# A change to a kernel

A Trainium2 kernel in Tile. Each change is traced through the code before it is run; then its result is given, and at the end why.

## The kernel

This version passes the check below. Parts that the changes do not touch are left out, as marked.

~~~python
from contextlib import ExitStack
import concourse.bass as bass
import concourse.tile as tile
from concourse import mybir
from concourse._compat import with_exitstack
F32 = mybir.dt.float32
AF = mybir.ActivationFunctionType
ALU = mybir.AluOpType
AX = mybir.AxisListType
PSUM = bass.MemoryType.PSUM
DRAM = bass.MemoryType.DRAM
H = W = 56
L = H * W
C = 192
CP = 96
D1 = 576
CH = 448
NCH = L // CH
TT = 112
WS, SHIFT, NH, HD = 7, 3, 6, 32
PT_ = WS * 2 * WS
DI, NS, R = 384, 16, 12
ND = DI // 128
NG = 2
NP = NS // NG
SLAB, SLAB_F = 10048, 2688
PACE = 0.95
@with_exitstack
def model(ctx: ExitStack, tc: tile.TileContext, a: dict, out: bass.AP):
    nc = tc.nc
    B = out.shape[0]
    const = ctx.enter_context(tc.tile_pool(name="const", bufs=1))
    dram = ctx.enter_context(tc.tile_pool(name="dram", bufs=1, space=DRAM))
    def load_const(pool, name, eng=None):
        t = pool.tile(list(a[name].shape), F32, name=name + "_sb")
        (eng or nc.sync).dma_start(out=t, in_=a[name])
        return t
    ident = load_const(const, "ident")
    gmat = load_const(const, "gmat")
    eps5 = const.tile([128, 1], F32, name="eps5")
    nc.vector.memset(eps5, 1e-5)
    stats0 = const.tile([CP, B, 2, 2], F32, name="stats0")
    ext = [dram.tile([D1, TT], F32, name=f"ext{i}") for i in range(2)]
    qv_d = [dram.tile([L, D1], F32, name=f"qv{b}") for b in range(B)]
    o_d = [[dram.tile([L, D1], F32, name=f"o{i}_{b}") for b in range(B)] for i in range(2)]
    x1_d, x2_d, x3_d = ([dram.tile([C, L], F32, name=f"x{i}_{b}") for b in range(B)] for i in (1, 2, 3))
    z_d = [dram.tile([128, ND, L], F32, name=f"z{b}") for b in range(B)]
    xc_d, bc_d = (
        [[dram.tile(shape, F32, name=f"{n}{o}_{b}") for b in range(B)] for o in range(2)]
        for n, shape in (("xc", [128, ND, L]), ("bc", [64, L]))
    )
    dl_d = [[dram.tile([128, ND, L], F32, name=f"dl{s}_{b}") for b in range(B)] for s in range(4)]
    bmask_d = dram.tile([PT_, 4, 6, PT_], F32, name="bmask_d")
    dg2_d = dram.tile([CP, 2, 9, CP], F32, name="dg2_d")
    dg3_d = dram.tile([128, ND, 9, 128], F32, name="dg3_d")
    def blocks(ap):
        return ap.rearrange("(k p) l -> p k l", p=CP)
    def group_stats(x, sp, ps, mean_out, rstd_out):
        st = sp.tile([CP, 2, NCH, 6], F32, name="gn_st")
        mv = sp.tile([CP, 2, 2], F32, name="gn_mv")
# ... lines 61 to 64 left out
        pm = ps.tile([128, 512], F32, name="ps_gn", tag="ps")
        nc.tensor.matmul(pm[:CP, 0:2], gmat, mv[:, :, 0], start=True, stop=True)
        nc.vector.tensor_copy(mean_out, pm[:CP, 0:2])
        dm = sp.tile([CP, 2], F32, name="gn_dm")
# ... lines 69 to 71 left out
        pv = ps.tile([128, 512], F32, name="ps_gn", tag="ps")
        nc.tensor.matmul(pv[:CP, 0:2], gmat, dm, start=True, stop=True)
        sd = sp.tile([CP, 2], F32, name="gn_sd")
        nc.scalar.activation(sd, pv[:CP, 0:2], AF.Sqrt, bias=eps5[:CP])
        nc.vector.reciprocal(rstd_out, sd)
    def normalize(dst, src, mean, rstd):
        nc.vector.tensor_scalar(dst, src, mean, rstd, ALU.subtract, ALU.mult)
    with tc.tile_pool(name="rpe", bufs=2) as rp, tc.tile_pool(name="rpe_ps", bufs=2, space=PSUM) as rps:
        pos = load_const(rp, "pos")
        slope = load_const(rp, "slope")
        nc.vector.tensor_scalar(slope, slope, 0.0, 1.0, ALU.max, ALU.min)
        nc.vector.tensor_scalar(slope, slope, 1.0 - 0.95, 0.95, ALU.mult, ALU.add)
        zeros = rp.tile([CP, W - 1], F32, name="zeros")
        nc.vector.memset(zeros, 0.0)
        decay = rp.tile([CP, 6, TT], F32, name="decay")
        nc.vector.memset(decay, 1.0)
        for c in range(6):
            nc.vector.tensor_tensor_scan(
# ... lines 90 to 93 left out
                ALU.mult,
                ALU.add,
            )
            nc.vector.tensor_copy(decay[:, c, 0 : W - 1], decay[:, c, 2 * W - 2 : W - 1 : -1])
        for i in range(2):
# ... lines 99 to 101 left out
            h = rp.tile([32, TT], F32, name="rpe_h")
            nc.vector.tensor_scalar(h, pos, w0, b0, ALU.mult, ALU.add)
            nc.vector.tensor_scalar_max(h, h, 0.0)
            for j in range(3):
                ph = rps.tile([128, 512], F32, name="ps_rpe")
                nc.tensor.matmul(ph[:32, :TT], ws[:, j, :], h, start=True, stop=True)
                h = rp.tile([32, TT], F32, name="rpe_h")
                nc.vector.tensor_scalar(h, ph[:32, :TT], bs[:, j : j + 1], 0.0, ALU.add, ALU.max)
            ea = rp.tile([CP, 6, TT], F32, name="rpe_ea")
            for c in range(6):
                pa = rps.tile([128, 512], F32, name="ps_rpe")
# ... lines 113 to 117 left out
    with (
        tc.tile_pool(name="qv_w", bufs=1) as wp,
        tc.tile_pool(name="qv", bufs=2) as sp,
        tc.tile_pool(name="qv_ps", bufs=2, space=PSUM) as ps,
        tc.tile_pool(name="qv_ps4", bufs=6, space=PSUM) as ps4,
    ):
        wqv = wp.tile([CP + 1, 2, 2 * D1], F32, name="wqv")
        nc.sync.dma_start(out=wqv[:CP, 0, :], in_=a["wqv"][0:CP])
        nc.sync.dma_start(out=wqv[:, 1, :], in_=a["wqv"][CP : 2 * CP + 1])
        for b in range(B):
            x = sp.tile([CP, 2, L], F32, name="x0")
            nc.sync.dma_start(out=x, in_=blocks(a["x"][b]))
            group_stats(x, sp, ps, stats0[:, b, :, 0], stats0[:, b, :, 1])
            xn = sp.tile([CP + 1, 2, L], F32, name="xn0")
# ... lines 132 to 134 left out
            for g in range(NCH):
                qv = sp.tile([TT, 4, D1], F32, name="qv")
                for t in range(4):
                    tok = slice((4 * g + t) * TT, (4 * g + t + 1) * TT)
                    sl = sp.tile([TT, 2 * D1], F32, name="sl", bufs=3)
                    for n in range(3):
                        pq = ps4.tile([TT, 384], F32, name="ps_qv")
# ... lines 142 to 149 left out
    NB = min(4, B)
    TC = 24
    G = NB * (H // 2)
    with (
        tc.tile_pool(name="tz", bufs=3) as sp,
        tc.tile_pool(name="tz_t", bufs=1) as tp,
        tc.tile_pool(name="tz_ps", bufs=8, space=PSUM) as ps,
    ):
        tm = [tp.tile([TT, TC, TT], F32, name=f"tm{i}") for i in range(3)]
# ... lines 159 to 161 left out
        for b0 in range(0, B, NB):
            for ax in range(2):
                def view(d, half, c0):
                    if ax == 0:
                        v = d.rearrange("(h w u) c -> u h w c", h=H, u=2)
                        return v[half, :, :, c0 : c0 + CP]
                    v = d.rearrange("(h u w) c -> u w h c", u=2, w=W)
                    return v[half, :, :, c0 : c0 + CP]
                for c0 in range(0, D1, CP):
                    x = sp.tile([TT, G, CP], F32, name="tzx")
# ... lines 172 to 177 left out
                    for c1 in range(0, CP, TC):
# ... lines 179 to 186 left out
                        for c2 in range(0, TC, 4):
                            po = ps.tile([TT, 4, G], F32, name="ps_tz")
                            for c in range(4):
                                nc.tensor.matmul(
                                    po[:, c, :], t[:, c2 + c, :], x[:, :, c1 + c2 + c], start=True, stop=True
                                )
                            cs = slice(c1 + c2, c1 + c2 + 4)
                            copy = nc.vector.tensor_copy if (c2 // 4) % 2 else nc.scalar.copy
                            copy(
                                x[:, :, cs].rearrange("p (b g) c -> p b g c", b=NB)[:, :, ::-1, :],
                                po.rearrange("p c (b g) -> p b g c", b=NB),
                            )
                    for b in range(NB):
                        for u in range(2):
                            nc.gpsimd.dma_start(
                                out=view(o_d[ax][b0 + b], 1 - u, c0),
                                in_=x[u * W : (u + 1) * W, b * 28 : (b + 1) * 28, :],
                            )
    with (
        tc.tile_pool(name="w", bufs=1) as wp,
        tc.tile_pool(name="sc", bufs=2) as sp,
        tc.tile_pool(name="bc", bufs=NP) as bcp,
        tc.tile_pool(name="ps_a", bufs=2, space=PSUM) as psa,
        tc.tile_pool(name="ps_y", bufs=1, space=PSUM) as psy,
        tc.tile_pool(name="ps", bufs=2, space=PSUM) as ps,
    ):
        p_b, o_b, qkv_b, pr_b = (load_const(wp, n) for n in ("p_b", "o_b", "qkv_b", "pr_b"))
        cb2, cb3, dt_b = (load_const(wp, n) for n in ("cb2", "cb3", "dt_b"))
        ln_g, ln_b, w_out, w_dt = (load_const(wp, n) for n in ("ln_g", "ln_b", "w_out", "w_dt"))
        negA = load_const(wp, "A_logs")
        nc.scalar.activation(negA, negA, AF.Exp)
        nc.vector.tensor_scalar_mul(negA, negA, -1.0)
        Dsum = wp.tile([128, ND], F32, name="Dsum")
        ones = wp.tile([128, 128], F32, name="ones")
        nc.vector.memset(ones, 1.0 / DI)
        zero2 = wp.tile([128, NG], F32, name="zero2")
        nc.vector.memset(zero2, 0.0)
        fold = wp.tile([128, 64], F32, name="fold")
        for r in (0, 64):
            nc.vector.tensor_copy(fold[r : r + 64, :], ident[r : r + 64, r : r + 64])
        ysum = wp.tile([128, ND, L], F32, name="ysum")
        slab = wp.tile([128, SLAB], F32, name="slab")
        slab_f = wp.tile([128, SLAB_F], F32, name="slab_f")
        def carve(base, parts, *shapes):
            views, at = [], 0
            for shape in shapes:
                n = 1
                for m in shape:
                    n *= m
                v = base[:parts, at : at + n]
                if len(shape) > 1:
                    names = [f"a{i}" for i in range(len(shape))]
                    v = v.rearrange(
                        f"p ({' '.join(names)}) -> p {' '.join(names)}", **dict(zip(names[1:], shape[1:]))
                    )
                views.append(v)
                at += n
            assert at <= base.shape[1], (at, base.shape)
            return views
        def bank():
            return ps.tile([128, 512], F32, name="ps_f")
        Ds = carve(slab, 128, (ND, 4))[0]
        nc.sync.dma_start(out=Ds, in_=a["Ds"])
        nc.vector.tensor_reduce(Dsum, Ds, axis=AX.X, op=ALU.add)
        bias, bmask, masks = carve(slab, PT_, (NH, WS, 2, WS), (4, 6, PT_), (4, PT_))
        nc.sync.dma_start(out=masks, in_=a["masks"])
        nc.gpsimd.memset(bias, 0.0)
        for i in range(WS):
            for u in range(2):
# ... lines 256 to 278 left out
        st = wp.tile([CP, 2, NCH, 6], F32, name="gn_st")
        mv = wp.tile([CP, 2, 2], F32, name="gn_mv")
        dm = wp.tile([CP, 2], F32, name="gn_dm")
        mr = wp.tile([CP, 2, 2], F32, name="gn_mr")
        nb = wp.tile([128, 8], F32, name="nb")
        vb = wp.tile([CP, 2], F32, name="vb")
        mxs = wp.tile([PT_, 2, 6], F32, name="mxs")
        def group_norm(n):
            for k in range(2):
                nc.vector.bn_aggr(out=mv[:, k, :], in_=st[:, k, :n].rearrange("p j s -> p (j s)"))
            p = bank()
            nc.tensor.matmul(p[:CP, 0:2], gmat, mv[:, :, 0], start=True, stop=True)
            yield 1, 0
            nc.vector.tensor_copy(mr[:, :, 0], p[:CP, 0:2])
# ... lines 293 to 296 left out
            p = bank()
            nc.tensor.matmul(p[:CP, 0:2], gmat, dm, start=True, stop=True)
            yield 1, 0
            nc.scalar.activation(mr[:, :, 1], p[:CP, 0:2], AF.Ln, bias=eps5[:CP])
            nc.scalar.activation(mr[:, :, 1], mr[:, :, 1], AF.Exp, scale=-0.5)
            yield 0, 0
        def absorb(w, stats, bias_in, bias_out, rows, cols, c0=0):
# ... lines 304 to 316 left out
            yield 1, 0
            if bias_in is None:
                nc.scalar.activation(bias_out, p[:rows, :cols], AF.Copy, scale=-1.0)
            else:
                nc.vector.tensor_sub(bias_out, bias_in, p[:rows, :cols])
            yield 0, 0
        def gate(b):
# ... lines 324 to 327 left out
            def load_x(j):
                nc.sync.dma_start(out=x[:, j % 2], in_=blocks(a["x"][b])[:, :, j * CH : (j + 1) * CH])
            def load_ot(n):
                j, c = divmod(n, 3)
                for i in range(2):
                    nc.sync.dma_start(
                        out=ot[:, n % 2, i],
                        in_=o_d[i][b][j * CH : (j + 1) * CH, c * C : (c + 1) * C].rearrange(
                            "(t p) c -> p t c", p=TT
                        ),
                    )
# ... lines 339 to 342 left out
            for j in range(NCH):
# ... lines 344 to 346 left out
                for c in range(6):
                    yield 0, 1
                    p = bank()
                    for k in range(2):
                        nc.tensor.matmul(
                            p[:CP, :CH], w_p[:, k, c * CP : (c + 1) * CP], x[:, j % 2, k, :], start=k == 0, stop=k == 1
                        )
                    yield 1, 0
                    nc.scalar.activation(s[:, c, :], p[:CP, :CH], AF.Identity, bias=nb[:CP, c : c + 1])
                nc.scalar.activation(s, s, AF.Silu)
                for c in range(6):
                    n = 3 * j + c // 2
                    if c % 2 == 0 and n + 1 < 3 * NCH:
                        load_ot(n + 1)
                    yield 0, 1
                    p = bank()
                    for t in range(4):
                        for i in range(2):
                            nc.tensor.matmul(
                                p[:CP, t * TT : (t + 1) * TT],
# ... lines 367 to 373 left out
                for m in range(2):
# ... lines 375 to 381 left out
                    xm = x[:, j % 2, m, :]
                    nc.vector.scalar_tensor_tensor(xm, p[:CP, :CH], o_b[:, m : m + 1], xm, ALU.add, ALU.add)
                    nc.vector.bn_stats(out=st[:, m, j, :], in_=xm)
                nc.sync.dma_start(out=blocks(x1_d[b])[:, :, tok], in_=x[:, j % 2])
            yield 0, 0
            yield from group_norm(NCH)
        def attention(b):
# ... lines 389 to 408 left out
            def rows(wh):
                r0 = wh * WS + SHIFT
                return [(0, WS, r0)] if r0 + WS <= H else [(0, H - r0, r0), (H - r0, WS, 0)]
            def image(d, k, i0, i1, h0):
                return d[k * CP : (k + 1) * CP, h0 * W : (h0 + i1 - i0) * W].rearrange("p (h w) -> p h w", w=W)
            def load_x(wh):
                for i0, i1, h0 in rows(wh):
                    for k in range(2):
                        nc.sync.dma_start(out=xs[:, wh % 2, k, i0:i1, :W], in_=image(x1_d[b], k, i0, i1, h0))
            load_x(0)
            yield 0, 0
# ... lines 420 to 433 left out
            for wh in range(H // WS):
# ... lines 435 to 458 left out
                for q in range(4):
                    kind = 2 * (wh == 7) + (q == 3)
                    def scores(p, hh, t):
                        row = slice(hh * HD, (hh + 1) * HD)
                        nc.tensor.matmul(
                            p[:PT_, t * PT_ : (t + 1) * PT_], qk[row, t, q, :], qk[row, 2 + t, q, :], start=True, stop=True
                        )
                    def biased(p, hh):
                        nc.vector.scalar_tensor_tensor(
                            S[:, 2 * hh : 2 * hh + 2, :],
                            p[:PT_, : 2 * PT_].rearrange("p (t m) -> p t m", t=2),
                            HD**-0.5,
                            bmask[:, kind, 2 * hh : 2 * hh + 2, :],
                            ALU.mult,
                            ALU.add,
                        )
                    yield 0, 2
# ... lines 476 to 485 left out
                        scores(p, 2, t)
                    pv = p[:PT_, 2 * PT_ : 2 * PT_ + C]
                    for k in range(2):
                        nc.tensor.matmul(pv, xw[:, k, q, :], w_qkv[:, k, 2 * C :], start=k == 0, stop=k == 1)
                    yield 1, 0
                    nc.scalar.copy(v, pv)
                    biased(p, 2)
                    mx, sm = mxs[:, 0], mxs[:, 1]
                    nc.vector.tensor_reduce(mx, S, axis=AX.X, op=ALU.max, negate=True)
                    yield 0, 0
                    for e in range(6):
                        nc.scalar.activation(
                            S[:, e, :], S[:, e, :], AF.Exp, bias=mx[:, e : e + 1], accum_out=sm[:, e : e + 1]
                        )
                    nc.vector.reciprocal(sm, sm)
                    yield 0, 0
                    for e in range(6):
                        nc.scalar.activation(S[:, e, :], S[:, e, :], AF.Copy, scale=sm[:, e : e + 1])
                    for g in range(2):
                        yield 0, 1
                        p = bank()
                        for e in range(3):
                            nc.tensor.transpose(
                                p[:PT_, e * PT_ : (e + 1) * PT_], S[:, 3 * g + e, :], ident[:PT_, :PT_]
                            )
                        yield 1, 0
                        nc.scalar.copy(
                            ST[:, 3 * g : 3 * g + 3, :].rearrange("p a m -> p (a m)"), p[:PT_, : 3 * PT_]
# ... lines 514 to 516 left out
                    for t in range(2):
                        for hh in range(3):
                            h = 3 * t + hh
                            nc.tensor.matmul(
                                p[hh * HD : (hh + 1) * HD, t * PT_ : (t + 1) * PT_],
                                v[:, h * HD : (h + 1) * HD],
                                ST[:, 2 * hh + t, :],
                                start=True,
                                stop=True,
                            )
                    yield 1, 0
                    nc.scalar.copy(oT[:, :, q, :], p[:CP, : 2 * PT_].rearrange("p (t m) -> p t m", t=2))
                for m in range(2):
# ... lines 530 to 541 left out
                    for cd, cs in ((slice(0, W - SHIFT), slice(SHIFT, W)), (slice(W - SHIFT, W), slice(0, SHIFT))):
                        nc.vector.scalar_tensor_tensor(
                            x[:, m, :, cs], pi[:, :, cd], vb[:, m : m + 1], x[:, m, :, cs], ALU.add, ALU.add
                        )
                for i0, i1, h0 in rows(wh):
                    for k in range(2):
                        nc.sync.dma_start(out=image(x2_d[b], k, i0, i1, h0), in_=x[:, k, i0:i1, :W])
            yield 0, 0
        def conv2(b):
            dg, xh, xp, xo = carve(slab, CP, (2, 9, CP), (2, 2, 10, W), (2, 2, 10, W + 2), (2, 2, CH))
            nc.sync.dma_start(out=dg, in_=dg2_d)
            def span(j):
                return max(8 * j - 1, 0), min(8 * j + 9, H)
            def load_x(j):
                r0, r1 = span(j)
                at = r0 - (8 * j - 1)
                for k in range(2):
                    nc.sync.dma_start(
                        out=xh[:, j % 2, k, at : at + r1 - r0, :],
                        in_=x2_d[b][k * CP : (k + 1) * CP, r0 * W : r1 * W].rearrange("p (h w) -> p h w", w=W),
                    )
# ... lines 563 to 573 left out
            for j in range(NCH):
# ... lines 575 to 577 left out
                if j + 1 < NCH:
                    load_x(j + 1)
                else:
                    nc.scalar.activation(xp[:, u, :, 9, :], ident[:CP, : 2 * W + 4].rearrange("p (k w) -> p k w", k=2), AF.Copy, scale=0.0)
                for k in range(2):
# ... lines 583 to 590 left out
                for k in range(2):
# ... lines 592 to 604 left out
                    nc.vector.scalar_tensor_tensor(
# ... lines 606 to 608 left out
                        xh[:, u, k, 1:9, :].rearrange("p h w -> p (h w)"),
                        ALU.add,
                        ALU.add,
                    )
                    nc.vector.bn_stats(out=st[:, k, j, :], in_=xo[:, u, k, :])
# ... lines 614 to 616 left out
        def inner(b):
# ... lines 618 to 620 left out
            for d in range(ND):
# ... lines 622 to 624 left out
                def load_x(j):
                    nc.sync.dma_start(out=x[:, j % 2], in_=blocks(x3_d[b])[:, :, j * CH : (j + 1) * CH])
# ... lines 627 to 631 left out
                for j in range(NCH):
                    if j + 1 < NCH:
                        load_x(j + 1)
                    for u in range(2):
# ... lines 636 to 642 left out
                        if u:
                            nc.scalar.activation(zt[:, j % 2, :], p[:, :CH], AF.Identity, bias=nb[:, 1:2])
                            nc.sync.dma_start(out=z_d[b][:, d, j * CH : (j + 1) * CH], in_=zt[:, j % 2, :])
                        else:
                            nc.scalar.activation(
                                xp[:, 8 * j + 1 : 8 * j + 9, 1 : W + 1],
# ... lines 649 to 662 left out
                            xp[:, 8 * j + dy : 8 * j + dy + 8, dx : dx + W],
                            start=t == 0,
                            stop=t == 8,
                        )
                        if t in (4, 8):
                            yield 1, 0
                    nc.scalar.activation(
                        xc[:, j * CH : (j + 1) * CH], p[:, :CH], AF.Identity, bias=cb3[:, d : d + 1]
                    )
                yield 0, 0
                nc.scalar.activation(xc, xc, AF.Silu)
                nc.sync.dma_start(out=xc_d[0][b][:, d, :], in_=xc)
                xT = xp.rearrange("p h w -> p (h w)")[:, :L]
                for j in range(NCH):
                    if j % 2 == 0:
                        yield 0, 0
                    nc.scalar.copy(
                        xT.rearrange("p (w h) -> p h w", h=H)[:, 8 * j : 8 * j + 8, :],
                        xc[:, j * CH : (j + 1) * CH].rearrange("p (h w) -> p h w", w=W),
                    )
                nc.sync.dma_start(out=xc_d[1][b][:, d, :], in_=xT)
                yield 0, 0
        def steps(b):
            w_x, xc, rc, dl = carve(slab, 128, (2, ND, 128), (2, ND, CH), (2, CH), (2, ND, CH))
            nc.sync.dma_start(out=w_x, in_=a["w_x"])
            todo = [(o, j) for o in range(2) for j in range(NCH)]
            def load_x(n):
                o, j = todo[n]
                nc.sync.dma_start(out=xc[:, n % 2], in_=xc_d[o][b][:, :, j * CH : (j + 1) * CH])
            load_x(0)
            yield 0, 0
            for n, (o, j) in enumerate(todo):
                tok = slice(j * CH, (j + 1) * CH)
                if n + 1 < len(todo):
                    load_x(n + 1)
                yield 0, 1
# ... lines 699 to 704 left out
                for d in range(ND):
                    yield 0, 2
                    held = []
                    for s in range(2):
                        row = slice(32 * s, 32 * s + R)
                        held.append(bank())
                        nc.tensor.matmul(
                            held[s][:, :CH], w_dt[row, o, d * 128 : (d + 1) * 128], rc[row, n % 2, :], start=True, stop=True
                        )
                    yield 2, 0
                    for s in range(2):
                        nc.scalar.activation(
                            dl[:, s, d, :], held[s][:, :CH], AF.Identity, bias=dt_b[:, 2 * o + s, d : d + 1]
                        )
                for s in range(2):
                    nc.scalar.activation(dl[:, s], dl[:, s], AF.Softplus)
                    nc.sync.dma_start(out=dl_d[2 * o + s][b][:, :, tok], in_=dl[:, s])
            yield 0, 0
        def front(b):
            yield from gate(b)
            yield from attention(b)
            yield from conv2(b)
            yield from inner(b)
            yield from steps(b)
        def finish(b, j):
            yc, sq, rs, x3 = carve(slab_f, 128, (ND, CH), (ND, CH // 2), (CH // 2,), (2, CH // 2))
            x3 = x3[:CP]
            n = CH // 2
            def mean(p, src, n):
                for d in range(ND):
                    nc.tensor.matmul(p[:, :n], ones, src[:, d, :], start=d == 0, stop=d == ND - 1)
            y = ysum[:, :, j * CH : (j + 1) * CH]
            yield 0, 1
            p = bank()
            mean(p, y, CH)
            yield 1, 0
            nc.vector.tensor_sub(yc, y, p[:, :CH].unsqueeze(1).to_broadcast([128, ND, CH]))
            for u in range(2):
                tok = slice(j * CH + u * n, j * CH + (u + 1) * n)
                yu = yc[:, :, u * n : (u + 1) * n]
                nc.scalar.activation(sq, yu, AF.Square)
                yield 0, 1
                p = bank()
                mean(p, sq, n)
                yield 1, 0
                nc.scalar.activation(rs, p[:, :n], AF.Ln, bias=eps5)
                nc.scalar.activation(rs, rs, AF.Exp, scale=-0.5)
                nc.sync.dma_start(out=sq, in_=z_d[b][:, :, tok])
                nc.sync.dma_start(out=x3, in_=blocks(x3_d[b])[:, :, tok])
                yield 0, 0
                nc.gpsimd.tensor_mul(yu, yu, rs.unsqueeze(1).to_broadcast([128, ND, n]))
                yield 0, 0
                nc.scalar.activation(sq, sq, AF.Silu)
                for d in range(ND):
                    nc.scalar.activation(
                        yu[:, d, :], yu[:, d, :], AF.Identity, scale=ln_g[:, d : d + 1], bias=ln_b[:, d : d + 1]
                    )
                yield 0, 0
                nc.gpsimd.tensor_mul(yu, yu, sq)
                yield 0, 1
                p = bank()
                for m in range(2):
                    for d in range(ND):
                        nc.tensor.matmul(
                            p[:CP, m * n : (m + 1) * n],
                            w_out[:, d, m * CP : (m + 1) * CP],
                            yu[:, d, :],
                            start=d == 0,
                            stop=d == ND - 1,
                        )
                    yield 1, 0
                nc.vector.tensor_add(x3, x3, p[:CP, :CH].rearrange("p (m n) -> p m n", m=2))
                nc.sync.dma_start(out=blocks(out[b])[:, :, tok], in_=x3)
            yield 0, 0
        def scan_view(t, slot, j):
            if slot < 2:
                return t[:, j * CH : (j + 1) * CH].rearrange("p (u v) -> p u v", v=H)
            return t.rearrange("p (h w) -> p w h", w=W)[:, 8 * j : 8 * j + 8, :]
        chunks = [
            (b, slot, j)
            for b in range(B)
            for slot in range(4)
            for j in (range(NCH - 1, -1, -1) if slot % 2 else range(NCH))
        ]
        pairs = [(i, d, k) for i in range(len(chunks)) for d in range(ND) for k in range(NP)]
        bms, cms, deltas, dus, xcs, states, hss, das, hcs, yps, ysb = ({} for _ in range(11))
        def load_bc(i, k):
            b, slot, j = chunks[i]
            for ts, name, r0 in ((bms, "bm", 0), (cms, "cm", NS)):
                ts[i, k] = bcp.tile([128, NG, CH], F32, name=name)
                r = slot % 2 * 32 + r0 + NG * k
                src = bc_d[slot // 2][b][r : r + NG, j * CH : (j + 1) * CH]
                nc.sync.dma_start(out=ts[i, k], in_=src.unsqueeze(0).to_broadcast([128, NG, CH]))
        def load_xc(i, d):
            b, slot, j = chunks[i]
            t = sp.tile([128, CH], F32, name="xcd", bufs=4)
            nc.sync.dma_start(out=t, in_=xc_d[slot // 2][b][:, d, j * CH : (j + 1) * CH])
            return t
        def load_delta(i):
            b, slot, j = chunks[i]
            delta = deltas[i] = sp.tile([128, ND, CH + 2], F32, name="delta")
            nc.gpsimd.memset(delta[:, :, 0 : CH + 2 : CH + 1], 1e30)
            nc.sync.dma_start(out=delta[:, :, 1 : CH + 1], in_=dl_d[slot][b][:, :, j * CH : (j + 1) * CH])
        def times_x(i, d):
            du = dus[i, d] = sp.tile([128, 1, CH], F32, name="du", bufs=4)
            nc.gpsimd.tensor_mul(du[:, 0, :], deltas[i][:, d, 1 : CH + 1], xcs.pop((i, d)))
        def tokens(i):
            return (slice(0, CH), CH, 0) if chunks[i][1] % 2 else (slice(1, CH + 1), 0, CH)
        def on_pool(d, k):
            return (d * NP + k) * 5 % 12 < 5
        def inject(g):
            i, d, k = pairs[g]
            hs = hss[g] = sp.tile([128, NG, CH + 1], F32, name="hs", bufs=5)
            nc.gpsimd.tensor_mul(hs[:, :, tokens(i)[0]], dus[i, d].to_broadcast([128, NG, CH]), bms[i, k])
        def initial(g):
            i, d, k = pairs[g]
            src = zero2 if i % NCH == 0 else states[i - 1][:, d, NG * k : NG * k + NG]
            nc.scalar.copy(hss[g][:, :, tokens(i)[1]], src)
        def decay(g):
            i, d, k = pairs[g]
            slot = chunks[i][1]
            dA = psa.tile([128, 1024], F32, name="ps_a")
            dA = das[g] = dA[:, : NG * (CH + 1)].rearrange("p (n t) -> p n t", n=NG)
            at = slot % 2
            for n in range(NG):
                c = NG * k + n
                nc.scalar.activation(
                    dA[:, n, :], deltas[i][:, d, at : at + CH + 1], AF.Exp, scale=negA[:, slot, d, c : c + 1]
                )
        def scan(g):
            i, d, k = pairs[g]
            step = slice(None, None, -1) if chunks[i][1] % 2 else slice(None)
            dA, hs = (t.rearrange("p n t -> p (n t)")[:, step] for t in (das[g], hss[g]))
            h = hs if on_pool(d, k) else dA
            nc.vector.tensor_tensor_scan(h, dA, hs, 0.0, ALU.mult, ALU.add)
        def times_c(g, eng):
            i, d, k = pairs[g]
            h = hss[g] if on_pool(d, k) else das[g]
            hc = hcs[g] = sp.tile([128, NG, CH], F32, name="hc", tag="hc", bufs=4)
            eng.tensor_mul(hc, h[:, :, tokens(i)[0]], cms[i, k])
        def keep_state(g):
            i, d, k = pairs[g]
            if i not in states:
                states[i] = sp.tile([128, ND, NS], F32, name="state")
            h = hss[g] if on_pool(d, k) else das[g]
            nc.scalar.copy(states[i][:, d, NG * k : NG * k + NG], h[:, :, tokens(i)[2]])
        def add_up(g):
            i, d, k = pairs[g]
            if k == 0:
                yps[i, d] = psy.tile([128, 2, 512], F32, name="ps_y")
            for r in range(2):
                row = slice(64 * r, 64 * r + 64)
                for n in range(NG):
                    nc.tensor.matmul(
                        yps[i, d][64 * n : 64 * n + 64, r, :CH],
                        ident[row, row],
                        hcs[g][row, n, :],
                        start=k == 0,
                        stop=k == NP - 1,
                    )
        def sums(i, d):
            b, slot, j = chunks[i]
            sb = sp.tile([128, 2, CH], F32, name="ysb", tag="hc", bufs=4)
            nc.scalar.copy(sb, yps[i, d][:, :, :CH])
            x = load_xc(i, d) if slot == 0 else None
            yield 0, 1
            pf = bank()
            for r in range(2):
                nc.tensor.matmul(pf[64 * r : 64 * r + 64, :CH], fold, sb[:, r, :], start=True, stop=True)
            yield 1, 0
            tok = slice(j * CH, (j + 1) * CH)
            if slot == 0:
                nc.vector.scalar_tensor_tensor(
                    ysum[:, d, tok], x, Dsum[:, d : d + 1], pf[:, :CH], ALU.mult, ALU.add
                )
            else:
                yv = scan_view(ysum[:, d], slot, j)
                nc.vector.tensor_add(yv, yv, pf[:, :CH].rearrange("p (u v) -> p u v", v=H))
            yield 0, 0
        class Parts:
            def __init__(self):
                self.clients = []
            def add(self, work, first=True):
                entry = [work, 0, 0]
                self.clients.insert(0 if first else len(self.clients), entry)
                return entry
            def resume(self, entry):
                got = next(entry[0], None)
                if got is None:
                    self.clients.remove(entry)
                else:
                    entry[1:] = got
            def step(self, n):
                for entry in list(self.clients):
                    if entry[1]:
                        self.resume(entry)
                for entry in list(self.clients):
                    for _ in range(n if entry is self.clients[-1] else 1):
                        if not entry[1] and entry[2] + sum(e[1] for e in self.clients) <= 2:
                            self.resume(entry)
                            if entry not in self.clients:
                                break
        def drain(work):
            for _ in work:
                pass
        drain(front(0))
        with tc.manual_schedule():
            for k in range(NP):
                load_bc(0, k)
            load_delta(0)
            for d in range(ND):
                xcs[0, d] = load_xc(0, d)
                times_x(0, d)
            ahead, last = 3, len(pairs) - 1
            for g in range(ahead):
                inject(g)
            initial(0), initial(1)
            decay(0)
            parts = Parts()
            due = 0.0
            fronts = {}
            for g, (i, d, k) in enumerate(pairs):
                b, slot, j = chunks[i]
                if i % (4 * NCH) == 0 and d == 0 and k == 0 and b + 1 < B:
                    fronts[b + 1] = parts.add(front(b + 1), first=False)
                more = i + 1 < len(chunks)
                if more and d == 1:
                    if k == 0:
                        if i + 1 in range(4 * NCH, len(chunks), 4 * NCH):
                            n = 0
                            while fronts[b + 1] in parts.clients:
                                parts.step(1)
                                n += 1
                            print("front of image", b + 1, "left over:", n)
                        load_delta(i + 1)
                        for e in range(ND):
                            xcs[i + 1, e] = load_xc(i + 1, e)
                    if k in (3, 4, 5):
                        times_x(i + 1, k - 3)
                pi, pd, pk = pairs[g - 1]
                if g + ahead <= last:
                    inject(g + ahead)
                if g and on_pool(pd, pk):
                    times_c(g - 1, nc.gpsimd)
                if g:
                    keep_state(g - 1)
                if g < last:
                    decay(g + 1)
                if g + 2 <= last:
                    initial(g + 2)
                scan(g)
                if not on_pool(d, k):
                    times_c(g, nc.vector)
                if g and pd == ND - 1 and pi + 1 < len(chunks):
                    load_bc(pi + 1, pk)
                if g >= 2:
                    add_up(g - 2)
                if k == 2 and g > NP:
                    parts.add(sums(*((i, d - 1) if d else (i - 1, ND - 1))))
                if slot == 0 and b > 0 and d == 0 and k == 5:
                    parts.add(finish(b - 1, j))
                due += PACE
                parts.step(int(due))
                due -= int(due)
            if on_pool(d, k):
                times_c(last, nc.gpsimd)
            for g in (last - 1, last):
                add_up(g)
            drain(sums(i, d))
            for j in range(NCH):
                drain(finish(B - 1, j))
def constants():
    import numpy as np
# ... lines 978 to 986 left out
    for last_row in range(2):
        for last_pair in range(2):
# ... lines 989 to 991 left out
            m = np.where(region[:, None] != region[None, :], f(-100.0), f(0.0))
            masks[:, 2 * last_row + last_pair, :] = np.where(window[:, None] != window[None, :], f(-1e30), m)
    return {"ident": np.eye(128, dtype=f), "gmat": gmat, "pos": pos, "masks": masks}
def layouts(i):
    import numpy as np
    def parts(v, p=CP):
        v = np.asarray(v)
        return v.reshape((-1, p) + v.shape[1:]).swapaxes(0, 1)
    def with_bias(w, b):
        return np.concatenate([np.asarray(w).T, np.asarray(b)[None]], axis=0)
    a = {"x": np.asarray(i["x"]).transpose(0, 3, 1, 2).reshape(-1, C, L)}
    p = "L0_conv_"
    a["wqv"] = np.concatenate(
        [with_bias(i[p + "q_w"], i[p + "q_b"]), with_bias(i[p + "v_w"], i[p + "v_b"])], axis=1
    )
    a["w_p"], a["p_b"] = parts(np.asarray(i[p + "p_w"]).T), parts(i[p + "p_b"])
    a["w_o"], a["o_b"] = parts(np.asarray(i[p + "o_w"]).T), parts(i[p + "o_b"])
    a["slope"] = parts(np.asarray(i[p + "slope"])[0])
    for n, t in enumerate(("t1_", "t2_")):
        a[f"t{n}_w0"] = i[p + t + "w0"]
# ... lines 1012 to 1014 left out
        a[f"t{n}_wo"] = np.asarray(i[p + t + "wo"]).T
        a[f"t{n}_bo"] = parts(i[p + t + "bo"])
    p = "L1_conv_"
    a["w_qkv"], a["qkv_b"] = parts(np.asarray(i[p + "qkv_w"]).T), parts(i[p + "qkv_b"])
    a["w_pr"], a["pr_b"] = parts(np.asarray(i[p + "proj_w"]).T), parts(i[p + "proj_b"])
    table = np.asarray(i[p + "bias_table"])[::-1].T.reshape(2, 3, 2 * WS - 1, 2 * WS - 1)
    a["table"] = table.swapaxes(0, 1).reshape(NH, 2 * WS - 1, 2 * WS - 1)
    p = "L2_conv_"
    a["cw2"], a["cb2"] = parts(np.asarray(i[p + "w"]).reshape(9, C).T), parts(i[p + "b"])
    p = "L3_conv_"
    a["w_in"] = parts(np.asarray(i[p + "in_proj_w"]).T)
    a["cw3"] = parts(np.asarray(i[p + "conv_w"]).reshape(DI, 9), 128)
    a["cb3"] = parts(i[p + "conv_b"], 128)
    order = [0, 2, 1, 3]
    xw, dw = np.asarray(i[p + "x_proj_w"]), np.asarray(i[p + "dt_w"])
    w_x = np.zeros((DI, 2, 128), np.float32)
    w_dt = np.zeros((128, 2, DI), np.float32)
    for s, k in enumerate(order):
# ... lines 1033 to 1035 left out
        w_dt[32 * r : 32 * r + R, o] = dw[k].T
    a["w_x"], a["w_dt"] = parts(w_x, 128).transpose(0, 2, 1, 3), w_dt
    a["dt_b"] = np.asarray(i[p + "dt_b"])[order].reshape(4, ND, 128).transpose(2, 0, 1)
    a["A_logs"] = np.asarray(i[p + "A_logs"]).reshape(4, ND, 128, NS)[order].transpose(2, 0, 1, 3)
    a["Ds"] = np.asarray(i[p + "Ds"]).reshape(4, ND, 128).transpose(2, 1, 0)
    a["ln_g"], a["ln_b"] = parts(i[p + "ln_g"], 128), parts(i[p + "ln_b"], 128)
    a["w_out"] = parts(np.asarray(i[p + "out_proj_w"]).T, 128)
    a.update(constants())
    return {k: np.ascontiguousarray(v) for k, v in a.items()}
def kernel(**inputs):
# ... lines 1046 to 1050 left out
    aps = {
        k: nc.dram_tensor(f"in_{k}_dram", v.shape, mybir.dt.from_np(v.dtype), kind="ExternalInput").ap()
        for k, v in arrays.items()
    }
    out = nc.dram_tensor("out_dram", arrays["x"].shape, F32, kind="ExternalOutput").ap()
# ... lines 1056 to 1061 left out
~~~

## The check

Each version is built for the chip and then run in the instruction-level simulator with its race detector on. The run must end, and the outputs must be finite and agree with the reference within bounds. A version can fail by a data race, a semaphore race, a deadlock, NaN or inf, wrong values, a read of memory that it has not written, or a refusal by the build. The simulator fills memory that was never written with NaN and refuses most reads of bytes that still belong to an earlier tile. Tile gives a tile its slot at its first write; tiles of one tag take their slots in the order in which the code first writes them, while other ready work may be reordered; a deadlock over slots is found when the kernel is built.

## Change 1, to the kernel above

~~~diff
--- before.py
+++ after.py
@@ -24,7 +24,7 @@
 NG = 2
 NP = NS // NG
 SLAB, SLAB_F = 10048, 2688
-PACE = 0.95
+PACE = 1.0
 @with_exitstack
 def model(ctx: ExitStack, tc: tile.TileContext, a: dict, out: bass.AP):
     nc = tc.nc
@@ -243,6 +243,8 @@
                 at += n
             assert at <= base.shape[1], (at, base.shape)
             return views
+        def usual_functions():
+            nc.scalar.preload_act_table_set("natural_log_exp_and_others")
         def bank():
             return ps.tile([128, 512], F32, name="ps_f")
         Ds = carve(slab, 128, (ND, 4))[0]
@@ -353,7 +355,9 @@
                         )
                     yield 1, 0
                     nc.scalar.activation(s[:, c, :], p[:CP, :CH], AF.Identity, bias=nb[:CP, c : c + 1])
+                yield 0, 0, 5.0
                 nc.scalar.activation(s, s, AF.Silu)
+                usual_functions()
                 for c in range(6):
                     n = 3 * j + c // 2
                     if c % 2 == 0 and n + 1 < 3 * NCH:
@@ -492,15 +496,19 @@
                     biased(p, 2)
                     mx, sm = mxs[:, 0], mxs[:, 1]
                     nc.vector.tensor_reduce(mx, S, axis=AX.X, op=ALU.max, negate=True)
-                    yield 0, 0
+                    yield 0, 0, 0.9
                     for e in range(6):
                         nc.scalar.activation(
                             S[:, e, :], S[:, e, :], AF.Exp, bias=mx[:, e : e + 1], accum_out=sm[:, e : e + 1]
                         )
+                        if e == 2:
+                            yield 0, 0, 0.9
                     nc.vector.reciprocal(sm, sm)
-                    yield 0, 0
+                    yield 0, 0, 0.9
                     for e in range(6):
                         nc.scalar.activation(S[:, e, :], S[:, e, :], AF.Copy, scale=sm[:, e : e + 1])
+                        if e == 2:
+                            yield 0, 0, 0.9
                     for g in range(2):
                         yield 0, 1
                         p = bank()
@@ -669,8 +677,9 @@
                     nc.scalar.activation(
                         xc[:, j * CH : (j + 1) * CH], p[:, :CH], AF.Identity, bias=cb3[:, d : d + 1]
                     )
-                yield 0, 0
+                yield 0, 0, 5.5
                 nc.scalar.activation(xc, xc, AF.Silu)
+                usual_functions()
                 nc.sync.dma_start(out=xc_d[0][b][:, d, :], in_=xc)
                 xT = xp.rearrange("p h w -> p (h w)")[:, :L]
                 for j in range(NCH):
@@ -716,8 +725,10 @@
                         nc.scalar.activation(
                             dl[:, s, d, :], held[s][:, :CH], AF.Identity, bias=dt_b[:, 2 * o + s, d : d + 1]
                         )
+                yield 0, 0, 5.2
+                nc.scalar.activation(dl, dl, AF.Softplus)
+                usual_functions()
                 for s in range(2):
-                    nc.scalar.activation(dl[:, s], dl[:, s], AF.Softplus)
                     nc.sync.dma_start(out=dl_d[2 * o + s][b][:, :, tok], in_=dl[:, s])
             yield 0, 0
         def front(b):
@@ -753,8 +764,10 @@
                 nc.sync.dma_start(out=x3, in_=blocks(x3_d[b])[:, :, tok])
                 yield 0, 0
                 nc.gpsimd.tensor_mul(yu, yu, rs.unsqueeze(1).to_broadcast([128, ND, n]))
-                yield 0, 0
+                yield 0, 0, 3.3
                 nc.scalar.activation(sq, sq, AF.Silu)
+                usual_functions()
+                yield 0, 0, 1.4
                 for d in range(ND):
                     nc.scalar.activation(
                         yu[:, d, :], yu[:, d, :], AF.Identity, scale=ln_g[:, d : d + 1], bias=ln_b[:, d : d + 1]
@@ -788,6 +801,9 @@
         ]
         pairs = [(i, d, k) for i in range(len(chunks)) for d in range(ND) for k in range(NP)]
         bms, cms, deltas, dus, xcs, states, hss, das, hcs, yps, ysb = ({} for _ in range(11))
+        delta2 = wp.tile([128, 2, ND, CH + 2], F32, name="delta2")
+        for u in range(2):
+            nc.gpsimd.memset(delta2[:, u, :, 0 : CH + 2 : CH + 1], 1e30)
         def load_bc(i, k):
             b, slot, j = chunks[i]
             for ts, name, r0 in ((bms, "bm", 0), (cms, "cm", NS)):
@@ -802,8 +818,7 @@
             return t
         def load_delta(i):
             b, slot, j = chunks[i]
-            delta = deltas[i] = sp.tile([128, ND, CH + 2], F32, name="delta")
-            nc.gpsimd.memset(delta[:, :, 0 : CH + 2 : CH + 1], 1e30)
+            delta = deltas[i] = delta2[:, i % 2]
             nc.sync.dma_start(out=delta[:, :, 1 : CH + 1], in_=dl_d[slot][b][:, :, j * CH : (j + 1) * CH])
         def times_x(i, d):
             du = dus[i, d] = sp.tile([128, 1, CH], F32, name="du", bufs=4)
@@ -811,7 +826,7 @@
         def tokens(i):
             return (slice(0, CH), CH, 0) if chunks[i][1] % 2 else (slice(1, CH + 1), 0, CH)
         def on_pool(d, k):
-            return (d * NP + k) * 5 % 12 < 5
+            return (d * NP + k) * 3 % 8 < 3
         def inject(g):
             i, d, k = pairs[g]
             hs = hss[g] = sp.tile([128, NG, CH + 1], F32, name="hs", bufs=5)
@@ -883,27 +898,31 @@
             yield 0, 0
         class Parts:
             def __init__(self):
-                self.clients = []
+                self.clients, self.time = [], 0.0
             def add(self, work, first=True):
-                entry = [work, 0, 0]
+                entry = [work, 0, 0, 0.0]
                 self.clients.insert(0 if first else len(self.clients), entry)
                 return entry
             def resume(self, entry):
+                self.time -= entry[3]
                 got = next(entry[0], None)
                 if got is None:
                     self.clients.remove(entry)
-                else:
-                    entry[1:] = got
-            def step(self, n):
-                for entry in list(self.clients):
-                    if entry[1]:
+                    return
+                entry[1:3] = got[:2]
+                entry[3] = got[2] if len(got) > 2 else 0.6 if got[0] else 0.3
+            def step(self, time):
+                self.time = min(self.time + time, 2.0)
+                old = [e for e in self.clients if e[1]]
+                for entry in old + [e for e in self.clients if e not in old]:
+                    while self.time > 0 and entry in self.clients:
+                        if entry[1] and entry not in old:
+                            break
+                        if entry in old:
+                            old.remove(entry)
+                        if entry[2] + sum(e[1] for e in self.clients if e is not entry) > 2:
+                            break
                         self.resume(entry)
-                for entry in list(self.clients):
-                    for _ in range(n if entry is self.clients[-1] else 1):
-                        if not entry[1] and entry[2] + sum(e[1] for e in self.clients) <= 2:
-                            self.resume(entry)
-                            if entry not in self.clients:
-                                break
         def drain(work):
             for _ in work:
                 pass
@@ -921,7 +940,6 @@
             initial(0), initial(1)
             decay(0)
             parts = Parts()
-            due = 0.0
             fronts = {}
             for g, (i, d, k) in enumerate(pairs):
                 b, slot, j = chunks[i]
@@ -933,14 +951,14 @@
                         if i + 1 in range(4 * NCH, len(chunks), 4 * NCH):
                             n = 0
                             while fronts[b + 1] in parts.clients:
-                                parts.step(1)
+                                parts.step(9)
                                 n += 1
-                            print("front of image", b + 1, "left over:", n)
+                            print("front of image", b + 1, "left over:", n, g)
                         load_delta(i + 1)
                         for e in range(ND):
                             xcs[i + 1, e] = load_xc(i + 1, e)
-                    if k in (3, 4, 5):
-                        times_x(i + 1, k - 3)
+                    if k in (5, 6, 7):
+                        times_x(i + 1, k - 5)
                 pi, pd, pk = pairs[g - 1]
                 if g + ahead <= last:
                     inject(g + ahead)
@@ -957,15 +975,13 @@
                     times_c(g, nc.vector)
                 if g and pd == ND - 1 and pi + 1 < len(chunks):
                     load_bc(pi + 1, pk)
-                if g >= 2:
-                    add_up(g - 2)
                 if k == 2 and g > NP:
                     parts.add(sums(*((i, d - 1) if d else (i - 1, ND - 1))))
                 if slot == 0 and b > 0 and d == 0 and k == 5:
                     parts.add(finish(b - 1, j))
-                due += PACE
-                parts.step(int(due))
-                due -= int(due)
+                parts.step(PACE * (0.4 if on_pool(d, k) else 1.4))
+                if g >= 2:
+                    add_up(g - 2)
             if on_pool(d, k):
                 times_c(last, nc.gpsimd)
             for g in (last - 1, last):
~~~

### Trace

1. The diff, hunk by hunk.
 - `PACE` 0.95 → 1.0. It now scales a time, not a count.
 - `usual_functions()`: a ScalarE table preload with no tensor operand.
 - gate: a yield with cost 5.0 before `Silu`, then the preload.
 - attention: costs 0.9, and two extra yields inside the `e` loops over `S` and `sm`.
 - inner: cost 5.5 before `Silu` on `xc`, then the preload.
 - steps: one `Softplus` over all of `dl` after a yield of 5.2. Two DMAs follow.
 - finish: costs 3.3 and 1.4 around `Silu` on `sq`, with one extra yield.
 - `delta2` [128,2,3,450] in `wp` replaces two `delta` slots of `sp`. Its borders are set once.
 - `on_pool` pattern becomes 3/8.
 - `Parts`: time budget, held entries first, inner `while`.
 - Forced loop uses `step(9)`. `times_x` moves to k = 5, 6, 7.
 - `add_up(g - 2)` moves behind `parts.add(sums(...))` and `parts.step`.

2. Table preload. Could an activation read a wrong set? By the Trainium skill's ScalarE page, a back-end pass puts a load before each activation that needs one, and a function missing from the active set gives garbage without a fault. The preload writes no tensor. The set name is one that page lists, with exp and ln. How the builder treats this call is not printed, so nothing is concluded from it.

3. `dl` is (2, ND, CH) per partition. `dl[:, s, d, :]` is written for every s and d before the combined `Softplus`, and both DMAs read after it. Tile tracks these accesses, so the merge gives the same values.

4. `delta2`: 2·3·450·4 = 10,800 bytes, what two slots of `delta` took. Borders 0 and 449 hold 1e30, and the DMA writes only `1 : CH + 1`, so they persist. For `load_delta(i + 1)` at d=1, k=0, the half `(i + 1) % 2` was last read by chunk i-1, whose last `decay` was traced earlier. In-tile WAR edges cover it.

5. `times_x` at k=5..7 of d=1: is `du` ready for `inject`? `inject(g + 3)` needs du(i+1,0) at d=2, k=5, well after d=1, k=5. For slots (4), du(i+1,2) at k=7 reuses du(i,1), whose last inject (1,7) was traced at k=4. That closes. The split attention loops touch only `S`, `sm` and `mx`, each private to this one front generator, and `sm` is complete before `reciprocal`.

6. PSUM totals: `psa` 2×2 banks, `psy` 1×2 banks, `ps` 2×1, so 8 in all. There is exactly one `ps_y` slot. At k=2, `add_up(g - 2)` is the k=0 pair, which creates a new `ps_y` tile. Its first matmul must wait until the previous tile is released, and the last reader of that tile is `nc.scalar.copy(sb, yps[i, d][:, :, :CH])`, the first action of `sums`.

 In the old code that copy was traced right after `add_up`, in the same iteration. `sums` is inserted at the front and has `entry[2] == 0`. With `held ≤ 2` it gets one resume in the same `step`, apart from a zero count when it is the only client. PE waited briefly and ACT reached the copy.

7. Does the new `step` also guarantee that resume? The loop is `while self.time > 0 and entry in self.clients`. `resume` subtracts `entry[3]` without a floor. Before the heavy activations the costs are 5.0 (7 per image), 5.5 (3 per image) and 5.2 (14 per image). Credit per iteration is 0.4 for pool pairs and 1.4 otherwise, and 8 divides 24, so `k * 3 % 8` is 0,3,6,1,4,7,2,5: pool at k = 0, 3, 6.

 Take a 5.2 resume at k=0 starting from time 0.4. It leaves -4.8. Then k=1 gives -3.4, k=2 gives -2.0, k=3 gives -1.6, k=4 gives -0.2 and k=5 gives +1.2. Nothing at all is resumed at k=2, 3 or 4, and `sums` first runs in the step of k=5.

8. What is traced meanwhile?
 - k=0: `hc`(0) is a pool pair, so its product is traced at k=1.
 - k=1: `hc`(0), then `hc`(1).
 - k=2: `hc`(2), then `add_up`(0), blocked on the `ps_y` slot.
 - k=3: no new `hc` (pair 3 is a pool pair). `add_up`(1) queues behind on PE.
 - k=4: `hc`(3) on Pool, `hc`(4) on DVE.
 - k=5: `hc`(5), then at last the `sums` copy into `sb`.

 Tag `hc` has `bufs=4` and also holds `ysb`. Tiles 0, 1, 2, 3 occupy all four slots. Tile 0 is released only by the matmuls of `add_up`(0). Those wait for the old `ps_y`, which waits for the copy. The copy writes `sb`, which needs an `hc` slot behind tiles 4 and 5. Tile 4 needs tile 0's slot. The cycle is closed: `hc`(4) → `add_up`(0) → copy → `sb` → slot of tag `hc`.

9. Could a slot be spare? An older `sb` or `hc`(7) is already released by then, and those are the slots 0..3 took. No fifth slot exists. Would a one-step delay survive? With the copy in the step of k=3, the order is 0, 1, 2, `sb`, and the fourth slot is free, so it does. The fatal condition is a budget of at most 0 after both k=2 and k=3.

10. How often is that met? A cost of 5.0 to 5.5 paid at k=7 from +0.4 gives about -4.8, then -4.4, -3.0, -1.6 (k=2), -1.2 (k=3), +0.2 at k=4, whose step comes after `hc`(4) is traced: fatal. Payment at k=0 or k=1 is fatal too. So about three phases of eight are fatal, with 24 such payments per further image. These fronts exist only when B > 1. B is not printed, but the image-overlap code (`fronts[b + 1]`, `finish(b - 1, j)`) serves only that case. It is unlikely that all payments miss those phases.

11. Second route: with the copy late, a client may put a bank matmul on PE behind the blocked `add_up`, and its evacuation on ACT ahead of the copy. ACT then waits for PE and PE for ACT. This is the same kind of failure.

12. Weighing. Steps 2 to 5 show no wrong values and no unwritten read. The loss of the guaranteed `sums` resume at k=2, with one `ps_y` slot and four `hc` slots, produces a slot cycle that schedule order cannot break. Tile would find it at the build. The forecast is a deadlock. The remaining doubt is B and the exact phases, which depend on left-out yields.

Verdict before the run: it deadlocks (chance of passing: 21 in 100).

### Result

The version deadlocked.

~~~text
DeadlockException: Deadlock detected!
Tile ps_y_12218 (needed by I-12219, InstMatmult from kernel.py::873) is waiting for a slot of tag 'ps_y' (without tag= or offset=, a tile's tag is its name) of pool 'ps_y' (bufs=1); all of that tag's slots are held by ps_y_12077.
Tile hc_12245 (needed by I-12246, InstTensorTensor from kernel.py::859) is waiting for a slot of tag 'hc' (without tag= or offset=, a tile's tag is its name) of pool 'sc' (bufs=4); all of that tag's slots are held by hc_12194, hc_12202, hc_12216, hc_12237.
Tile hs_12313 (needed by I-12314, InstTensorTensor from kernel.py::833) is waiting for a slot of tag 'hs' (without tag= or offset=, a tile's tag is its name) of pool 'sc' (bufs=5); all of that tag's slots are held by hs_12208, hs_12223, hs_12235, hs_12269, hs_12296.
If the tiles on a line above must be live at the same time, raise bufs= for their tag or give some of them another tag.
  line 1072, in kernel: with tile.TileContext(nc) as tc:
~~~

## Trying a fix

Steps 7 and 8 found it: `step` lost the guaranteed `sums` copy. `ps_y_12218` at line 873 waits for `ps_y_12077`, `hc_12245` at 859 for four `hc` tiles, and `hs_12313` at 833 for five. `sums` and the `ysum` reads of `finish` need deadlines independent of `self.time`.

~~~diff
--- before.py
+++ after.py
@@ -921,7 +921,16 @@
                         if entry in old:
                             old.remove(entry)
-                        if entry[2] + sum(e[1] for e in self.clients if e is not entry) > 2:
+                        held = sum(e[1] for e in self.clients if e is not entry)
+                        if not entry[1] and max(entry[2], 1) + held > 2:
                             break
                         self.resume(entry)
+            def rush(self, entry, count):
+                while count and entry in self.clients:
+                    others = [e for e in self.clients if e is not entry and e[1]]
+                    if not entry[1] and max(entry[2], 1) + sum(e[1] for e in others) > 2:
+                        self.resume(others[0])
+                    else:
+                        self.resume(entry)
+                        count -= 1
         def drain(work):
             for _ in work:
@@ -977,7 +986,13 @@
                     load_bc(pi + 1, pk)
                 if k == 2 and g > NP:
-                    parts.add(sums(*((i, d - 1) if d else (i - 1, ND - 1))))
+                    late = parts.add(sums(*((i, d - 1) if d else (i - 1, ND - 1))))
+                    parts.rush(late, 1)
+                if k == 5 and g > NP:
+                    parts.rush(late, 99)
                 if slot == 0 and b > 0 and d == 0 and k == 5:
-                    parts.add(finish(b - 1, j))
+                    if j:
+                        parts.rush(fin, 99)
+                    fin = parts.add(finish(b - 1, j))
+                    parts.rush(fin, 3)
                 parts.step(PACE * (0.4 if on_pool(d, k) else 1.4))
                 if g >= 2:
~~~

The copy now precedes `add_up(g - 2)` at k=2, and `sb` plus three products fit four `hc` slots. `sums` ends by k=5, before `finish` reads `ysum`; `finish` reads it before slot 0 overwrites it and ends before `slab_f` is reused. The spare-bank test covers `group_norm`, which takes a bank after `yield 0, 0`. Bank waits in left-out lines and numerical effects of the table preload remain risks, but the printed slot counts close. Chance of passing: 84 in 100.

The patched version passed the check.

The pass confirms that the `ps_y` cycle is gone; the patched version was not run on a chip. The patch cures the fault by giving up part of the budget: `sums` and some of `finish` run even at negative time, and `rush` also resumes another client that holds a bank when no bank is spare. No run tested the spare-bank test or the `finish` deadlines alone. "Ends before `slab_f` is reused" is not enforced throughout: `if j:` leaves the last chunk's `finish` of an image without a deadline, a place still to mend.

## Why change 1 failed

The rule comes from the check's text: tiles of one tag are first written in the order in which the code writes them, and a tile takes its slot at that write. A copy that releases a single slot may be traced after the work that queues for it, as it was before the change. It must not stand behind a tile of the tag it writes whose slot only that queued work can release; here that tile is `hc`(4). Before the change, `sums` was resumed in the step of k = 2 or, when the count was zero and it was the only client, one step later.

On a chip. The build stops while the instructions are being ordered, so no program exists and nothing reaches a chip.

The trace in hindsight. Step 8 decided it: its order, tiles 0 to 3 in the four slots and tile 4 waiting, is what the ids show, and step 7 supplied the cause, the budget without a floor. The start at 0.4, and the three phases of eight in step 10, rest on assumed budgets and on left-out yields. The result settles the doubt about B: `drain(front(0))` never goes through `Parts`, so with B = 1 only `sums` would be a client, and its small costs cannot hold the budget negative. The heavy costs come from `front(b + 1)` or `finish(b - 1, j)`, and both need B above 1.

The second route, in step 11, does not show in the message, but the message lists only waits for slots and so does not rule it out; the cycle over `ps_y` and `hc` is closed without it. In the patched version `parts.rush(late, 1)` traces the copy before `add_up(g - 2)`, so neither route has a blocked `add_up` ahead of it.

To carry over. When a change meters helper work by a time budget, find the piece that releases a single-slot tile and count how many tiles of the tag it writes are traced before it at the worst budget. Here two withheld steps, k = 2 and k = 3, were enough to exhaust four slots.
